# A change to a kernel

A Trainium2 kernel in raw Bass. Each change is traced through the code before it is run; then its result is given, and at the end why.

## The inputs

From the reference program:

~~~python
kernel_name = 'mk_recurrent_d1_jaxref_r8_fd75f4'
~~~

The reference program's inputs, by name, type and shape:

~~~text
L0_attn_hidden: float32 [2, 1024, 128]
L0_attn_norm1_w: float32 [128]
L0_attn_norm2_w: float32 [128]
L0_attn_g_wq: float32 [128, 128]
L0_attn_g_kv_down: float32 [128, 32]
L0_attn_g_k_up: float32 [32, 32]
L0_attn_g_v_up: float32 [32, 32]
L0_attn_g_wo: float32 [128, 128]
L0_attn_l_wq: float32 [128, 128]
L0_attn_l_wk: float32 [128, 32]
L0_attn_l_wv: float32 [128, 32]
L0_attn_l_wo: float32 [128, 128]
L0_ffn_router_weight: float32 [8, 128]
L0_ffn_router_bias: float32 [8]
L0_ffn_gate_up_proj: float32 [8, 512, 128]
L0_ffn_gate_up_proj_bias: float32 [8, 512]
L0_ffn_down_proj: float32 [8, 128, 256]
L0_ffn_down_proj_bias: float32 [8, 128]
~~~

## The kernel

This version passes the check below. Parts that the changes do not touch are left out, as marked.

~~~python
import math
import concourse.bass as bass
from concourse import mybir
from contextlib import ExitStack
B, S, D = 2, 1024, 128
T = S // 128
H, KVH, HD = 16, 4, 8
J = H // KVH
WIN = 32
E, I = 8, 256
TOPK = 4
LIMIT, ALPHA = 7.0, 1.702
LN_EPS, RMS_EPS = 1e-5, 1e-6
# ... lines 14 to 19 stand in the diff
MAGIC = float(0x5F3759DF)
ROOT = 64.0 / 9.0
CH = 512
NCH = S // CH
IT = I // 128
WSCALE = 32.0
FAR = 32768.0
ACC = WSCALE * WSCALE
SILU_MAX = ALPHA * LIMIT / (1.0 + math.exp(-ALPHA * LIMIT))
HU = NCH * E * IT
DOWN_LAG = 3
FIRST_LOCAL, SECOND_LOCAL = 14, 72
PAIR_HALVES = 14
UNITS = [(b, t, kt) for b in range(B) for t in range(T) for kt in [t] + list(range(t))]
NU, NG = len(UNITS), len(UNITS) // B
ENDS = {u: UNITS[u][0] * T + UNITS[u][1] for u in range(NU) if u + 1 == NU or UNITS[u + 1][:2] != UNITS[u][:2]}
KEPT_BUSY = 8
LAG = 2
CLEARED, BANDED = (12, 17, 19, 23), 25
TURNS = {}
for end, tile in sorted(ENDS.items()):
    TURNS[max([end + 4] + [step + 2 * LAG + 1 for step in TURNS])] = tile
STAGES = [(b, ph) for ph in ("g", "l") for b in range(B)]
BETWEEN = range(1, 6)
HT = T // 2
HH = HT * HEADS
BLK = S // WIN
# ... lines 47 to 58 stand in the diff
NGUW = E
def schedule():
    def spread(main, side):
        out, at = [], 0
        for i, m in enumerate(main):
            to = (i + 1) * len(side) // len(main)
            out += [m] + side[at:to]
            at = to
        return out
    def Q(qh, first="stats", last="kz"):
        return [("Q", qh, k) for k in Q_STEPS[Q_STEPS.index(first):Q_STEPS.index(last) + 1]]
    def R(b, first="compare", last="wT1"):
        return [("R", b, k) for k in R_STEPS[R_STEPS.index(first):R_STEPS.index(last) + 1]]
    def G(lo, hi):
        return [("G", u) for u in range(lo, hi)]
    steps = []
# ... lines 75 to 81 stand in the diff
        for i, group in enumerate(groups):
            between[at + i] += group
# ... lines 84 to 90 stand in the diff
    taken = {0, 1, 5}
    for u, (b, t, kt) in enumerate(UNITS):
        tensor[max(u - 1, 0)] += 86 if t == kt else 0
    for end in ENDS:
        vector[end + 2] += 69
    for turn in TURNS:
        for i, (pe_load, dve_load) in enumerate(((45, 55), (11, 29), (30, 29))):
            tensor[turn + LAG * i] += pe_load
            vector[turn + LAG * i] += dve_load
    def room(items, at):
        used = {}
        for step in items:
            k = step[-1]
            while k in TENSOR_LOAD and (at in taken or tensor[at] + TENSOR_LOAD[k] > TENSOR_ROOM) or vector[at] + VECTOR_LOAD[k] > VECTOR_ROOM:
                at += 1
            if k in TENSOR_LOAD:
                taken.add(at)
            tensor[at] += TENSOR_LOAD.get(k, 0)
            vector[at] += VECTOR_LOAD[k]
            between[at].append(step)
            used[k] = at
            at += 2 if k == "norm" else 1
        return used
# ... lines 114 to 120 stand in the diff
            between[body["copies"] + 3] += Q(qh, "kz")
        free, emptied = body["project1"] + 1, body["rotate"]
        if qh in (3, 5):
            room(R(qh // 4, "wT0"), body["project1"] + 4)
    room(Q(6, "stats", "norm"), 65)
    for b, at in ((0, 8), (1, 36)):
        room(R(b, "compare", "weigh"), at)
    for u in range(NU + 2):
        steps += [("G", u)] + sorted(between[u], key=lambda step: step[-1] in TENSOR_LOAD)
    halves = 2 * (B * HU + DOWN_LAG)
    beside = [[] for _ in range(halves)]
    tail = [[("G", u)] + between[u] for u in range(NU + 2, max(TURNS) + 2 * LAG + 1)]
    for i, group in enumerate(tail):
        beside[1 + i * FIRST_LOCAL // len(tail)] += group
    for i, step in enumerate(Q(6, "xT", "kz") + Q(7)):
        beside[3 + 2 * i].append(step)
    for r in range(NPAIRS):
# ... lines 138 to 142 left out
        beside[at + 8].append(("L", r, "turn"))
        beside[at + 11].append(("L", r, "turn back"))
# ... lines 145 to 151 left out
    for n in range(B * HU + DOWN_LAG):
        for half in range(2):
            steps += [("F", n, half)] + beside[2 * n + half]
    steps += [("Y", B * NCH - 1, 0), ("Y", B * NCH - 1, 1), ("O", B * NCH - 1)]
    return steps
def gated_attention_moe_kernel(nc, hidden, n1, n2, g_wq, g_kvd, g_ku, g_vu, g_wo, l_wq, l_wk, l_wv, l_wo,
# ... lines 158 to 160 left out
    ACT = mybir.ActivationFunctionType
    AXX = mybir.AxisListType.X
    SCHEDULE = schedule()
    ctx = ExitStack()
    with ctx:
        def sb(name, shape, dt=fp32):
            return ctx.enter_context(nc.sbuf_tensor(name, shape, dt))
        def sem(name):
            return ctx.enter_context(nc.semaphore(name))
        k32 = sb("k32", [128, c32.shape[1]])
        ident = k32[:, 0:128]
        earlier = k32[:, 128:192]
        rope = {"g": k32[:, 192:320], "l": k32[:, 320:448]}
        on = sb("on", [128, 2, 128])
        wq_in = {"g": on[:, 0, :], "l": on[:, 1, :]}
        wkv_in = sb("wkv_in", [128, 2 * KVH * HD])
        kvd = sb("kvd", [128, 32])
# ... lines 178 to 187 stand in the diff
        guh = sb("guh", [128, 4 * E, 128], fp16)
        gul = sb("gul", [128, 4 * E, 128], fp16)
        dnT = sb("dnT", [128, 2 * E, D])
        dnb = sb("dnb", [E, D])
        xs = sb("xs", [128, B, T, D])
        x = sb("x", [128, B, T, D])
        xT = sb("xT", [128, HT * 128])
        xh = sb("xh", [128, B, S], fp16)
        xl = sb("xl", [128, B, S], fp16)
        xsq = sb("xsq", [128, HT, D])
        wide = xsq[:, 0:2, :].rearrange("p a b -> p (a b)")[:, 0:128 + WIN]
        stats = sb("stats", [128, HT, 6])
        mv = sb("mv", [128, HT, 2])
        rs = sb("rs", [128, 2, 4, HT])
        ntmp = sb("ntmp", [128, 2, HH])
        qk = sb("qk", [128, HH, HD])
        rot = sb("rot", [128, HH, HD])
# ... lines 205 to 214 left out
        P = sb("P", [128, 4, KVH * 512])
        vb = sb("vb", [128, B, BLK, KVH * VW])
        far = sb("far", [128, 128], fp16)
# ... lines 218 to 221 left out
        lg = sb("lg", [128, B, T, E])
# ... lines 223 to 238 left out
        ps = ctx.enter_context(nc.psum_tensor("ps", [128, 4096], fp32))
        def bank(i, n=1):
            return ps[:, i * 512:(i + n) * 512]
        PAIR = [bank(0, 2), bank(2, 2), bank(4, 2)]
        OB = bank(6)
        SIDE = bank(7)
        TURN = bank(3)
        LS = [bank(0), bank(1)]
        LO = bank(2)
        LOH = KVH * VW
        RING = [bank(4), bank(5), bank(6)]
        Y = bank(7)
        def local_p(lt):
            n = lt % 4
            at = (n % 2) * 4 * J * QW
            return P[:, n // 2, at:at + 4 * J * QW].rearrange("p (a j q) -> p a j q", a=4, j=J)
        def chain_bank(step):
# ... lines 256 to 263 stand in the diff
        s_gw = [sem(f"gate_up_weights_loaded_{i}") for i in range(E // 2)]
        s_ffn = sem("ffn_inputs_loaded")
        s_zero = sem("pads_written")
        s_band = sem("local_mask_written")
        s_vz = sem("v_blocks_cleared")
        s_vb = [sem(f"v_blocks_loaded_{b}") for b in range(B)]
        s_pw = sem("prep_product")
        s_pe_ = sem("prep_evacuated")
        s_tp = sem("ffn_weight_transposed")
        s_te = sem("ffn_weight_hi_written")
        s_tl = sem("ffn_weight_lo_written")
        s_x = [sem(f"x_loaded_{i}") for i in range(2 * B)]
        s_link = sem("vector_step")
        s_plink = sem("pool_step")
        s_xn = sem("normed")
        s_xtp = sem("x_transposed")
        s_xts = sem("xT_written")
        s_xh = sem("x_hi_written")
        s_xl = sem("x_lo_written")
        s_prj = sem("projected")
        s_pev = sem("projection_evacuated")
        s_sq = sem("squares_done")
        s_cos = sem("rope_cos_done")
        s_sin = sem("rope_sin_done")
        s_rot = sem("rotated")
# ... lines 289 to 295 stand in the diff
        s_cw = sem("combine_done")
        s_wtp = sem("combine_transposed")
        s_wts = sem("wT_written")
        s_wst = sem("combine_stored")
        s_wb = [sem(f"combine_broadcast_{i}") for i in range(2)]
        s_sc = sem("scores_done")
        s_ex = sem("exp_done")
        s_pv = sem("pv_done")
        s_lsc = sem("local_scores_done")
        s_lex = sem("local_exp_done")
        s_lpv = sem("local_pv_done")
        s_o = sem("o_evacuated")
        s_ot = sem("o_transposed")
        s_on = sem("o_normalised")
        s_ont = sem("on_transposed")
        s_ons = sem("onT_written")
        s_wo = sem("wo_done")
# ... lines 313 to 328 left out
        def _(sp):
# ... lines 330 to 333 left out
            for dst, src in ((kvd[:, :], g_kvd), (k32[:, :], c32), (kvu[:, 0:32], g_ku), (kvu[:, 32:64], g_vu),
                             (norm_w["g"][:, :], n1.rearrange("(p o) -> p o", o=1)), (wq_in["g"], g_wq),
                             (rw_in[:, :], r_w), (rb[:, :], r_b.rearrange("(o e) -> o e", o=1).to_broadcast([128, E]))):
                sp.dma_start(dst, src).then_inc(s_prep, 16)
# ... lines 338 to 341 left out
            for dst, src in ((gub_in[:, :], gu_b.rearrange("e (m j) -> (e m) j", j=128)), (dnb[:, :], dn_b),
                             (dn_in, dn_w.rearrange("e d i -> d e i"))):
                sp.dma_start(dst, src).then_inc(s_ffn, 16)
            for dst, src in ((norm_w["l"][:, :], n2.rearrange("(p o) -> p o", o=1)), (wo["g"][:, :], g_wo),
                             (wq_in["l"], l_wq), (wkv_in[:, 0:32], l_wk), (wkv_in[:, 32:64], l_wv), (wo["l"][:, :], l_wo)):
                sp.dma_start(dst, src).then_inc(s_att, 16)
# ... lines 348 to 357 left out
            def broadcast(g, half):
# ... lines 359 to 362 left out
                sp.dma_start(wb[:, es, :], w_dram[b, es, c * CH:(c + 1) * CH].rearrange("(o e) s -> o e s", o=1)
                             .to_broadcast([128, E // 2, CH])).then_inc(s_wb[half], 16)
            def qkv(qh, k):
                q, h = divmod(qh, 2)
                b, ph = STAGES[q]
                if k == "turn":
# ... lines 369 to 375 left out
                if k == "kz" and ph == "l":
# ... lines 377 to 384 left out
            def router(b, k):
                if k == "wT1":
# ... lines 387 to 404 left out
            steps = {"Q": qkv, "R": router, "F": ffn, "O": result}
            for kind, *args in SCHEDULE:
                if kind in steps:
                    steps[kind](*args)
            sp.wait_ge(s_st, B * NCH * 16)
        @block.tensor
        def _(pe):
# ... lines 412 to 415 left out
            side_read = [(s_pe_, 6)]
            def side_bank(read, count):
                pe.wait_ge(*side_read[0])
                side_read[0] = (read, count)
# ... lines 420 to 428 left out
            nc.tensor.transpose(SIDE[0:32, 0:128], kvd[:, :], ident).then_inc(s_pw, 1)
            nc.tensor.transpose(SIDE[:, 192:192 + E], rw_in[:, :], ident[0:E, 0:E]).then_inc(s_pw, 1)
            def first_weights():
                pe.wait_ge(s_pe_, 2)
                nc.tensor.matmul(SIDE[:, 128:192], kvdT[:, :], kvu[:, :], start=True, stop=True).then_inc(s_pw, 1)
            def weights(n):
                if n < NGUW:
                    pe.wait_ge(s_gw[n // 2], 16)
                if n == NGUW:
                    pe.wait_ge(s_ffn, 3 * 16)
                    pe.wait_ge(s_pe_, 4)
                    nc.tensor.transpose(SIDE[:, 256:256 + 4 * E], gub_in[:, :], ident[0:4 * E, 0:4 * E]).then_inc(s_pw, 1)
                if n >= NW:
                    return
                if n >= 3:
                    pe.wait_ge(s_te, n - 2)
                for i in range(4):
                    m = 4 * n + i
                    src = gu_in[:, m, :] if m < 4 * E else dn_in[:, (m - 4 * E) // IT, ((m - 4 * E) % IT) * 128:((m - 4 * E) % IT + 1) * 128]
                    last = nc.tensor.transpose(RING[n % 3][:, i * 128:(i + 1) * 128], src, ident)
                last.then_inc(s_tp, 1)
            def keep_busy(n):
                if n == 0:
                    pe.wait_ge(s_te, 1)
                    pe.wait_ge(s_zero, 7)
                    pe.wait_ge(s_pev, 2)
                nc.tensor.matmul(PAIR[0][:, 512:1024], far[:, :], guh[:, 0:4, :], start=True, stop=True)
# ... lines 456 to 462 stand in the diff
                    else:
                        pe.wait_ge(s_x1, b * T + (h + 1) * HT)
                    if 1 <= qh < 6:
                        side_bank(s_xts, qh + 1)
                    if qh >= 6:
                        value_bank_evacuated()
                        tokens_out[0] = qh + 1
                    for i in range(HT):
                        last = nc.tensor.transpose(XT[:, i * 128:(i + 1) * 128], x[:, b, h * HT + i, :], ident)
                    last.then_inc(s_xtp, 1)
                if k in ("project0", "project1"):
                    i = int(k[-1])
                    if i == 0:
                        pe.wait_ge(s_xts, qh + 1)
                        if qh == 0:
                            pe.wait_ge(s_pe_, 4)
                        if qh == 4:
                            pe.wait_ge(s_pe_, 7)
                    if 1 <= qh < 6:
                        side_bank(s_pev, 2 * qh + i + 1)
# ... lines 483 to 499 stand in the diff
                    if i == 0:
                        pe.wait_ge(s_cw, b + 1)
                    side_bank(s_wts, 2 * b + i + 1)
                    for j in range(HT):
                        last = nc.tensor.transpose(SIDE[0:E, j * 128:(j + 1) * 128], cw[:, i * HT + j, :], ident)
                    last.then_inc(s_wtp, 1)
            def scores(u):
                b, t, kt = UNITS[u]
                if kt == t:
# ... lines 509 to 515 stand in the diff
                banks = [PAIR[(2 * u + c // 2) % 3][:, (c % 2) * 512:(c % 2 + 1) * 512] for c in range(KVH)]
                for part in range(2):
                    if 2 * u + part > 2:
                        pe.wait_ge(s_ex, 2 * u + part - 2)
                    if kt == t:
                        queries = later[:, :].rearrange("p (o q) -> p o q", o=1).to_broadcast([128, J, 128])
                        for c in (2 * part, 2 * part + 1):
                            nc.tensor.matmul(banks[c], far[:, :], queries, start=True, stop=False)
                for c in range(KVH):
                    last = nc.tensor.matmul(banks[c], kT[32 * c:32 * c + 32, b, kt * 128:(kt + 1) * 128],
                                            qT[32 * c:32 * c + 32, b, :, t * 128:(t + 1) * 128], start=kt != t, stop=True)
                    if c % 2 == 1:
                        last.then_inc(s_sc, 1)
            def pv(u):
                b, t, kt = UNITS[u]
                p = b * T + t
                first = kt == t
                if first and p >= 1:
# ... lines 534 to 539 left out
            def o_transpose(p, at):
                if chain_bank(at) is SIDE:
                    side_bank(s_on, p + 1)
# ... lines 543 to 549 left out
            def on_transpose(p, at):
                if chain_bank(at) is SIDE:
                    side_bank(s_ons, p + 1)
# ... lines 553 to 556 left out
            def project_out(p, at):
                if chain_bank(at) is SIDE:
                    side_bank(s_x1, p + 1)
# ... lines 560 to 574 left out
            def local_scores(lt, half):
# ... lines 576 to 588 left out
                band = outside[:, :].rearrange("p (o q) -> p o q", o=1).to_broadcast([128, J, QW])
                for i in range(2):
                    nc.tensor.matmul(s[:, i * J * QW:(i + 1) * J * QW], far[:, :], band, start=True, stop=False)
# ... lines 592 to 595 left out
            def local_pv(r):
# ... lines 597 to 602 left out
                o = [LO[i * LOH:(i + 1) * LOH, :].rearrange("p (j q) -> p j q", q=128) for i in range(2)]
# ... lines 604 to 615 left out
            def local_step(r, k):
# ... lines 617 to 619 left out
                if k == "turn":
# ... lines 621 to 625 left out
                if k == "turn back":
# ... lines 627 to 635 left out
            def ffn(n, part):
# ... lines 637 to 639 left out
                def hidden(quarter, m, done):
                    if m >= 3:
                        pe.wait_ge(s_gs if (m - 3) % 2 == 0 else s_us, (m - 3) // 2 + 1)
                    for w, src in ((guh, xh), (guh, xl), (gul, xh)):
                        last = nc.tensor.matmul(RING[m % 3], w[:, 4 * e + quarter, :], src[:, b, x0:x0 + CH],
                                                start=(w, src) == (guh, xh), stop=w is gul)
# ... lines 646 to 671 left out
            def y_back(g, k):
                if k == 1:
# ... lines 674 to 676 left out
                    for i in range(CH // 128):
                        last = nc.tensor.transpose(LO[:, i * 128:(i + 1) * 128], yT[:, i * 128:(i + 1) * 128], ident)
                    last.then_inc(s_yt, 1)
            steps = {"P": first_weights, "Q": qkv, "R": router, "G": global_step, "S": local_scores, "L": local_step, "F": ffn, "Y": y_back,
                     "W": weights, "K": keep_busy}
            for kind, *args in SCHEDULE:
                if kind in steps:
                    steps[kind](*args)
        @block.scalar
        def _(act):
            def weights(n):
                if n >= NW:
                    return
                act.wait_ge(s_tp, n + 1)
                if n < NGUW:
                    nc.scalar.activation(gu_scaled[:, n, :], RING[n % 3], ACT.Copy, scale=WSCALE)
                    nc.scalar.activation(guh[:, 4 * n:4 * n + 4, :].rearrange("p a b -> p (a b)"), RING[n % 3], ACT.Copy,
                                         scale=WSCALE).then_inc(s_te, 1)
                else:
                    m = 4 * (n - NGUW)
                    nc.scalar.activation(dnT[:, m:m + 4, :].rearrange("p a b -> p (a b)"), RING[n % 3], ACT.Copy,
                                         scale=1.0 / (ALPHA * ACC)).then_inc(s_te, 1)
            def qkv(qh, k):
                q, h = divmod(qh, 2)
                b, ph = STAGES[q]
                banks = q_banks(qh)
                if k == "xT":
                    if qh in BETWEEN:
                        return
# ... lines 706 to 712 stand in the diff
                    act.wait_ge(s_pev, 2)
                    nc.scalar.activation(sq[:, :, :], qk[:, :, :], ACT.Square).then_inc(s_sq, 1)
                if k == "project0" and ph == "g":
                    act.wait_ge(s_xts, qh + 1)
                    nc.scalar.activation(xh[:, b, h * HT * 128:(h + 1) * HT * 128], xT[:, :], ACT.Copy, scale=WSCALE).then_inc(s_xh, 1)
            def router(b, k):
                if k == "rank":
                    act.wait_ge(s_lx, b + 1)
                    if b > 0:
                        act.wait_ge(s_wts, 2 * b)
                    nc.scalar.activation(cw[:, :, :], lg[:, b, :, :], ACT.Exp).then_inc(s_le, 1)
            def global_step(u):
                if 0 <= u < NU:
                    for part in range(2):
                        act.wait_ge(s_sc, 2 * u + part + 1)
                        if part == 0 and u >= 4:
                            act.wait_ge(s_pv, u - 3)
                        nc.scalar.activation(P[:, u % 4, part * 1024:(part + 1) * 1024], PAIR[(2 * u + part) % 3], ACT.Exp,
# ... lines 731 to 741 left out
            def local_step(r, k):
                if k == "values":
                    act.wait_ge(s_lpv, r + 1)
                    act.wait_ge(s_ot, B * T + r - 2)
                    nc.scalar.activation(oT[:, r % 3, :], LO, ACT.Copy).then_inc(s_o, 1)
# ... lines 747 to 756 left out
            def y_back(g, k):
# ... lines 758 to 760 left out
                else:
# ... lines 762 to 767 left out
                    nc.scalar.activation(YS[c], LO, ACT.Tanh,
                                         scale=0.5).then_inc(s_yth, 1)
            steps = {"Q": qkv, "R": router, "G": global_step, "E": local_job, "L": local_step, "F": ffn, "Y": y_back, "W": weights}
            for kind, *args in SCHEDULE:
                if kind in steps:
                    steps[kind](*args)
        @block.gpsimd
        def _(pool):
# ... lines 776 to 787 left out
            def key_after_query():
                link(nc.gpsimd.memset(far[:, :], FAR))
                link(nc.gpsimd.affine_select(out=far[:, :], in_=far[:, :], compare_op=ALU.is_ge, fill=0.0, base=0,
                                             pattern=[[1, 128]], channel_multiplier=-1))
                nc.gpsimd.affine_select(out=far[:, :], in_=far[:, :], compare_op=ALU.is_ge, fill=0.0, base=0,
# ... lines 793 to 814 left out
            def qkv(qh, k):
                h, ph = qh % 2, STAGES[qh // 2][1]
                if k == "project1":
# ... lines 818 to 823 left out
                    cos = rope[ph][:, h * HT * HD:(h + 1) * HT * HD].rearrange("p (t o d) -> p t o d", t=HT, o=1) \
                        .to_broadcast([128, HT, HEADS, HD])
                    nc.gpsimd.tensor_tensor(heads(rot), heads(qk), cos, ALU.mult).then_inc(s_cos, 1)
                if k == "squares":
                    pool.wait_ge(s_cos, qh + 1)
                    pool.wait_ge(s_sin, 2 * qh + 2)
                    nc.gpsimd.tensor_tensor(rot[:, :, :], rot[:, :, :], rtmp[:, :, :], ALU.add).then_inc(s_rot, 1)
# ... lines 831 to 835 left out
            def low_weights(n):
                pool.wait_ge(s_te, n + 1)
                nc.gpsimd.tensor_tensor(gul[:, 4 * n:4 * n + 4, :].rearrange("p a b -> p (a b)"), gu_scaled[:, n, :],
                                        guh[:, 4 * n:4 * n + 4, :].rearrange("p a b -> p (a b)"), ALU.subtract).then_inc(s_tl, 1)
            steps = {"Q": qkv, "G": global_step, "V": low_weights}
            for kind, *args in SCHEDULE:
                if kind in steps:
                    steps[kind](*args)
        @block.vector
        def _(dve):
# ... lines 846 to 850 left out
            def rsqrt(y, x, n, rounds=(0, 1)):
                t0, t1 = ntmp[:, 0, 0:n], ntmp[:, 1, 0:n]
                if 0 in rounds:
                    link(nc.vector.tensor_scalar(y.bitcast(i32), x.bitcast(i32), -0.5, MAGIC, ALU.mult, ALU.add))
                    link(nc.vector.scalar_tensor_tensor(t0, y, -0.5, y, ALU.mult, ALU.mult))
                    link(nc.vector.tensor_tensor(t1, t0, x, ALU.mult))
                    link(nc.vector.scalar_tensor_tensor(y, t1, 1.5, y, ALU.add, ALU.mult))
                if 1 in rounds:
                    link(nc.vector.tensor_tensor(t0, y, y, ALU.mult))
                    link(nc.vector.tensor_tensor(t1, t0, x, ALU.mult))
                    link(nc.vector.scalar_tensor_tensor(t0, t1, -10.0 / 3.0, t1, ALU.add, ALU.mult))
                    link(nc.vector.scalar_tensor_tensor(y, t0, 5.0, y, ALU.add, ALU.mult))
            def bcast(ap, n):
                m = ap.shape[1]
                return ap.rearrange("p (m o) -> p m o", o=1).to_broadcast([128, m, n])
            def projection_weights(ph):
                return nc.vector.tensor_scalar(wproj[ph][:, 0:H * HD].rearrange("p (j c d) -> p j c d", j=J, c=KVH),
                                               wq_in[ph].rearrange("p (c j d) -> p j c d", j=J, c=KVH),
                                               norm_w[ph][:, 0:1], None, ALU.mult)
            def weights(n):
                if n == NW:
                    dve.wait_ge(s_pw, 4)
                    bT = SIDE[:, 256:256 + 4 * E].rearrange("p (e m) -> p e m", m=4)
                    nc.vector.tensor_scalar(gub[:, :, 0:IT], bT[:, :, 0:IT], ALPHA, None, ALU.mult).then_inc(s_pe_, 1)
                    nc.vector.tensor_scalar(gub[:, :, IT:2 * IT], bT[:, :, IT:2 * IT], ACC, ACC, ALU.mult, ALU.add).then_inc(s_pe_, 1)
                    dve.wait_ge(s_att, 6 * 16)
                    projection_weights("l")
                    nc.vector.tensor_scalar(wproj["l"][:, H * HD:PROJ], wkv_in[:, :], norm_w["l"][:, 0:1], None, ALU.mult) \
                        .then_inc(s_pe_, 1)
            def qkv(qh, k):
                q, h = divmod(qh, 2)
                b, ph = STAGES[q]
                banks = q_banks(qh)
                ts = range(h * HT, (h + 1) * HT)
                if k == "stats" and ph == "g":
                    dve.wait_ge(s_x[qh], 16)
                    for i, t in enumerate(ts):
                        last = nc.vector.bn_stats(stats[:, i, :], xs[:, b, t, :])
                    link(last)
                    for i in range(HT):
                        last = nc.vector.bn_aggr(mv[:, i, :], stats[:, i, :])
                    link(last)
                    link(nc.vector.tensor_scalar(rs[:, qh % 2, 2, :], mv[:, :, 1], LN_EPS, ROOT, ALU.add, ALU.mult))
                    link(nc.vector.reciprocal(rs[:, qh % 2, 3, :], rs[:, qh % 2, 2, :]))
                    link(nc.vector.tensor_tensor(rs[:, qh % 2, 3, :], rs[:, qh % 2, 3, :], mv[:, :, 1], ALU.mult))
                    link(nc.vector.tensor_scalar(rs[:, qh % 2, 3, :], rs[:, qh % 2, 3, :], ROOT * ROOT, ROOT * RMS_EPS, ALU.mult, ALU.add))
                if k == "std" and ph == "g":
                    rsqrt(rs[:, qh % 2, 0:2, :].rearrange("p a t -> p (a t)"), rs[:, qh % 2, 2:4, :].rearrange("p a t -> p (a t)"), 2 * HT)
                if k == "norm" and ph == "g":
                    for i, t in enumerate(ts):
                        last = nc.vector.tensor_scalar(x[:, b, t, :], xs[:, b, t, :], mv[:, i, 0:1], rs[:, qh % 2, 0, i:i + 1],
                                                       ALU.subtract, ALU.mult)
                    last.then_inc(s_xn, 1)
                if k == "stats" and ph == "l":
                    s4 = xsq[:, :, :]
                    xx = x[:, b, h * HT:(h + 1) * HT, :]
                    dve.wait_ge(s_x1, b * T + (h + 1) * HT)
                    dve.wait_ge(s_band, 4)
                    link(nc.vector.tensor_tensor(s4, xx, xx, ALU.mult))
                    link(nc.vector.tensor_reduce(rs[:, qh % 2, 2, :], s4, AXX, ALU.add))
                    link(nc.vector.tensor_scalar(rs[:, qh % 2, 3, :], rs[:, qh % 2, 2, :], ROOT / D, ROOT * RMS_EPS, ALU.mult, ALU.add))
                if k == "std" and ph == "l":
                    rsqrt(rs[:, qh % 2, 1, :], rs[:, qh % 2, 3, :], HT)
# ... lines 914 to 920 stand in the diff
                if k in ("project0", "project1"):
                    i = int(k[-1])
                    if qh == 0:
                        dve.wait_ge(s_zero, 5)
# ... lines 925 to 933 stand in the diff
                                            r.rearrange("p (t o q) -> p t o q", o=1, q=1).to_broadcast([128, 2, KVH, HD]), ALU.mult) \
                        .then_inc(s_pev, 1)
                if k in ("swap", "squares"):
                    w = 0 if k == "swap" else 1
                    if qh > 0 and w == 0:
                        dve.wait_ge(s_rot, qh)
                    dve.wait_ge(s_pev, 2 * qh + 2)
                    sin = rope[ph][:, (T + h * HT) * HD:(T + (h + 1) * HT) * HD].rearrange("p (t o d w) -> p t o d w", t=HT, o=1, w=2)
                    q5 = qk[:, :, :].rearrange("p (t h) (d w) -> p t h d w", t=HT, w=2)
                    r5 = rtmp[:, :, :].rearrange("p (t h) (d w) -> p t h d w", t=HT, w=2)
                    nc.vector.tensor_tensor(r5[:, :, :, :, w], q5[:, :, :, :, 1 - w],
                                            sin[:, :, :, :, w].to_broadcast([128, HT, HEADS, HD // 2]), ALU.mult).then_inc(s_sin, 1)
                if k == "squares":
                    dve.wait_ge(s_sq, qh + 1)
                    link(nc.vector.tensor_reduce(msq[:, :], sq[:, :, :], AXX, ALU.add))
                if k == "newton1":
                    c = ROOT / (QKSCALE * QKSCALE)
                    link(nc.vector.tensor_scalar(msq[:, :], msq[:, :], c / HD, c * RMS_EPS, ALU.mult, ALU.add))
                    rsqrt(rn[:, :], msq[:, :], HH, (0,))
                if k == "newton2":
                    rsqrt(rn[:, :], msq[:, :], HH, (1,))
                if k == "rotate":
                    dve.wait_ge(s_rot, qh + 1)
                    link(nc.vector.tensor_tensor(rot[:, :, :], rot[:, :, :], bcast(rn[:, :], HD), ALU.mult))
                if k == "split":
                    if qh > 0:
                        for t in range(HT):
                            dve.wait_ge(s_turn[(qh - 1) % 2 * HT + t], 16 * ((qh - 1) // 2 + 1))
                    link(nc.vector.tensor_copy(stk[:, :, 0, :], rot[:, :, :]))
                    link(nc.vector.tensor_tensor(stk[:, :, 3, :], rot[:, :, :], stk[:, :, 0, :], ALU.subtract))
                if k == "copies":
                    st = stk[:, :, :, :].rearrange("p (t h) w d -> p t h w d", t=HT)
                    for w in range(2):
                        nc.vector.tensor_copy(st[:, :, 0:H, 1 + w, :], st[:, :, 0:H, 3 * w, :])
# ... lines 968 to 979 stand in the diff
            def router(b, k):
# ... lines 981 to 987 stand in the diff
                    nc.vector.tensor_tensor(cube(gt), other, mine, ALU.is_gt)
                    link(nc.vector.tensor_tensor(cube(eq), other, mine, ALU.is_equal))
                if k == "max":
                    link(nc.vector.tensor_reduce(mx[:, 0, :], lg[:, b, :, :], AXX, ALU.max))
                    nc.vector.tensor_tensor(lg[:, b, :, :], lg[:, b, :, :], bcast(mx[:, 0, :], E), ALU.subtract).then_inc(s_lx, 1)
                if k == "rank":
                    before = earlier.rearrange("p (o e) -> p o e", o=1).to_broadcast([128, T, E * E])
                    rows = eq.rearrange("p (t e) -> p t e", t=T)
                    link(nc.vector.tensor_tensor(rows, rows, before, ALU.mult))
                    link(nc.vector.tensor_tensor(gt, gt, eq, ALU.add))
                if k == "choose":
                    link(nc.vector.tensor_reduce(rank[:, :], gt.rearrange("p (a f) -> p a f", f=E), AXX, ALU.add))
                    dve.wait_ge(s_le, b + 1)
                    cwf = cw[:, :, :].rearrange("p t e -> p (t e)")
                    link(nc.vector.scalar_tensor_tensor(cwf, rank[:, :], TOPK - 0.5, cwf, ALU.is_lt, ALU.mult))
                if k == "weigh":
                    link(nc.vector.tensor_reduce(mx[:, 0, :], cw[:, :, :], AXX, ALU.add))
                    link(nc.vector.reciprocal(mx[:, 1, :], mx[:, 0, :]))
                    nc.vector.tensor_tensor(cw[:, :, :], cw[:, :, :], bcast(mx[:, 1, :], E), ALU.mult).then_inc(s_cw, 1)
                if k in ("wT0", "wT1"):
                    i = int(k[-1])
                    dve.wait_ge(s_wtp, 2 * b + i + 1)
                    nc.vector.tensor_copy(wT[:, b, i * HT * 128:(i + 1) * HT * 128], SIDE[0:E, :]).then_inc(s_wts, 1)
            def o_normalise(p, at):
# ... lines 1012 to 1014 left out
                nc.vector.tensor_tensor(on[:, p % 2, :].rearrange("p (c j d) -> p j c d", c=KVH, j=J), o[:, :, :, 0:HD],
                                        rec[:, p % 2, :].rearrange("p (j c o) -> p j c o", j=J, o=1).to_broadcast([128, J, KVH, HD]),
# ... lines 1017 to 1020 left out
            def residual(p, at):
                dve.wait_ge(s_wo, p + 1)
                xt = x[:, p // T, p % T, :]
                nc.vector.tensor_tensor(xt, chain_bank(at)[:, 128:256], xt, ALU.add).then_inc(s_x1, 1)
# ... lines 1025 to 1035 left out
            def local_step(r, k):
                p = B * T + r
                b, t0 = divmod(2 * r, T)
                if k == "turn":
# ... lines 1040 to 1042 left out
                    for i in range(2):
                        last = nc.vector.tensor_tensor(on[:, i, :].rearrange("p (c j d) -> p j c d", c=KVH, j=J), o[:, :, i, :, 0:HD],
                                                       rec[:, i, :].rearrange("p (j c o) -> p j c o", j=J, o=1).to_broadcast([128, J, KVH, HD]),
                                                       ALU.mult)
                    last.then_inc(s_on, 1)
                if k == "turn back":
                    dve.wait_ge(s_ont, p + 1)
                    nc.vector.tensor_copy(onT[:, :, :].rearrange("p a b -> p (a b)"), TURN[:, 0:256]).then_inc(s_ons, 1)
                if k == "project":
                    dve.wait_ge(s_wo, p + 1)
                    xt = x[:, b, t0:t0 + 2, :].rearrange("p a d -> p (a d)")
                    nc.vector.tensor_tensor(xt, TURN[:, 256:512], xt, ALU.add).then_inc(s_x1, 1)
            def ffn(n, part):
                if n < B * HU and part == 1:
# ... lines 1057 to 1062 left out
                    nc.vector.tensor_scalar(up[:, n % 4, :], RING[(2 * n + 1) % 3], gub[:, e, IT + i:IT + i + 1], ACC * (1.0 + LIMIT),
                                            ALU.add, ALU.min).then_inc(s_us, 1)
# ... lines 1065 to 1072 left out
                    dve.wait_ge(s_gw_, m + 1)
                    dve.wait_ge(s_us, m + 1)
                    nc.vector.scalar_tensor_tensor(up[:, m % 4, :], up[:, m % 4, :], ACC * (1.0 - LIMIT), a, ALU.max, ALU.mult).then_inc(s_a, 1)
            def y_back(g, k):
                if k == 1:
                    c = g % NCH
                    dve.wait_ge(s_yth, g + 1)
                    y = YS[c]
                    nc.vector.scalar_tensor_tensor(y, y, 1.0, LO, ALU.add, ALU.mult).then_inc(s_yd, 1)
            def result(g):
                b, c = divmod(g, NCH)
                ts = slice(c * CH // 128, (c + 1) * CH // 128)
                part = lambda a: a.rearrange("p t d -> p (t d)")
                y = YS[c]
                dve.wait_ge(s_x1, B * T + (b * T + (c + 1) * CH // 128) // 2)
                dve.wait_ge(s_yd, g + 1)
                link(nc.vector.scalar_tensor_tensor(y, y, 0.5, part(x[:, b, ts, :]), ALU.mult, ALU.mult))
                nc.vector.tensor_tensor(y, y, part(xs[:, b, ts, :]), ALU.add).then_inc(s_out, 1)
# ... lines 1091 to 1097 stand in the diff
            steps = {"P": first_weights, "Q": qkv, "R": router, "G": global_step, "L": local_step, "F": ffn, "Y": y_back,
                     "W": weights, "O": result}
            for kind, *args in SCHEDULE:
                if kind in steps:
                    steps[kind](*args)
_INS = ["L0_attn_hidden", "L0_attn_norm1_w", "L0_attn_norm2_w", "L0_attn_g_wq", "L0_attn_g_kv_down", "L0_attn_g_k_up",
        "L0_attn_g_v_up", "L0_attn_g_wo", "L0_attn_l_wq", "L0_attn_l_wk", "L0_attn_l_wv", "L0_attn_l_wo",
        "L0_ffn_router_weight", "L0_ffn_router_bias", "L0_ffn_gate_up_proj", "L0_ffn_gate_up_proj_bias",
        "L0_ffn_down_proj", "L0_ffn_down_proj_bias"]
def _constants():
    import numpy as np
    f = np.float32
    parts = [np.eye(128, dtype=f), np.tile(np.tril(np.ones((E, E), f), -1).reshape(1, -1), (128, 1))]
    for base in (1000000.0, 10000.0):
        inv = (f(1.0) / f(base) ** (np.arange(0, HD, 2, dtype=f) / f(HD))).astype(f)
        ang = np.arange(S, dtype=f)[:, None] * inv[None, :]
        cos, sin = np.cos(ang), np.sin(ang)
# ... lines 1115 to 1132 left out
~~~

## The check

Each version is built for the chip and then run in the instruction-level simulator with its race detector on. The run must end, and the outputs must be finite and agree with the reference within bounds. A version can fail by a data race, a semaphore race, a deadlock, NaN or inf, wrong values, a read of memory that it has not written, or a refusal by the build. The simulator fills memory that was never written with NaN and refuses most reads of bytes that still belong to an earlier tile. The race detector takes semaphore waits and drains, with what follows from them, as order. Queue order serves between TensorE's matmuls and transposes, except in the row-tile case below; on another engine it does not order a compute instruction's write after an earlier compute instruction's read, whatever the distance. It also counts as data races, when nothing orders them, two engines on one PSUM bank and 32-partition quadrant, reads included; two matmuls from different row tiles of one tiling mode into one bank and quadrant; and two Pool instructions in which different Q7 cores both read or both write the same 16 partitions, the cores being counted from each operand's start partition. A wait on an engine's compute instruction covers its earlier compute instructions. Most reads of SBUF or PSUM bytes last written under another tensor's name are refused, padding included.

## Change 1, to the kernel above

~~~diff
--- before.py
+++ after.py
@@ -14,6 +14,7 @@
 HEADS = H + KVH
 QK = HEADS * HD
 PROJ = QK + KVH * HD
+COLUMNS = {"g": PROJ + E, "l": PROJ}
 PARTS = 4
 QKSCALE = 64.0
 EXP_SCALE = 1.0 / (QKSCALE * QKSCALE * HD ** 0.5)
@@ -47,12 +48,12 @@
 QW = 2 * WIN
 VW = 16
 NPAIRS = B * T // 2
-Q_STEPS = ("stats", "std", "norm", "xT", "project0", "project1", "logits", "swap", "squares", "newton1",
+Q_STEPS = ("stats", "std", "norm", "xT", "project0", "project1", "low", "swap", "squares", "newton1",
            "newton2", "rotate", "split", "copies", "turn", "kz")
 R_STEPS = ("compare", "max", "rank", "choose", "weigh", "wT0", "wT1")
-TENSOR_LOAD = {"xT": 45, "project0": 76, "project1": 76, "logits": 40, "wT0": 45, "wT1": 45}
+TENSOR_LOAD = {"xT": 45, "project0": 76, "project1": 76, "wT0": 45, "wT1": 45}
 VECTOR_LOAD = {"stats": 150, "std": 130, "norm": 111, "xT": 69, "project0": 70, "project1": 70, "swap": 50, "squares": 130,
-               "logits": 90, "newton1": 120, "newton2": 100, "rotate": 82, "split": 132, "copies": 95,
+               "low": 70, "newton1": 120, "newton2": 100, "rotate": 82, "split": 132, "copies": 95,
                "compare": 125, "max": 45, "rank": 125, "choose": 90, "weigh": 90, "wT0": 69, "wT1": 69}
 TENSOR_ROOM, VECTOR_ROOM = 110, 215
 NW = (4 * E + 2 * E) // 4
@@ -75,7 +76,7 @@
     weights = [("W", n) for n in range(NW + 1)]
     lows = [("V", n) for n in range(NGUW)]
     steps += Q(0, "stats", "std") + Q(0, "norm", "xT") + [("P",)] + Q(1, "stats", "stats") + Q(0, "project0", "project1")
-    steps += spread(Q(0, "swap", "squares") + Q(0, "logits", "logits") + Q(0, "newton1", "rotate"), weights[:NW])
+    steps += spread(Q(0, "swap", "squares") + Q(0, "newton1", "rotate"), weights[:NW])
     steps += Q(0, "split", "turn") + Q(1, "std", "norm") + weights[NW:] + [("K", n) for n in range(KEPT_BUSY)] + [("G", -1)] + Q(1, "xT", "xT")
     between = [[] for _ in range(max(TURNS) + 2 * LAG + 1)]
     def place(at, groups):
@@ -84,7 +85,7 @@
     def one_by_one(items):
         return [[item] for item in items]
     place(0, [Q(1, "project0", "project0"), Q(1, "project1", "project1"), Q(1, "swap", "squares"), Q(1, "newton1", "newton2"),
-              Q(1, "rotate", "rotate"), Q(1, "split", "split") + Q(1, "logits", "logits"), Q(1, "copies", "turn")])
+              Q(1, "rotate", "rotate"), Q(1, "split", "split") + Q(1, "low", "low"), Q(1, "copies", "turn")])
     for i, low in enumerate(lows):
         place(12 + 3 * i, [[low]])
     tensor, vector = [0] * len(between), [0] * len(between)
@@ -114,7 +115,7 @@
     free, emptied = 7, 0
     for qh, earliest in ((2, 7), (3, 7), (4, 29), (5, 45)):
         head = room(Q(qh, "stats", "norm"), max(free, earliest))
-        body = room(Q(qh, "xT", "project1") + (Q(qh, "logits", "logits") if qh < 4 else []) + Q(qh, "swap", "copies"),
+        body = room(Q(qh, "xT", "project1") + (Q(qh, "low", "low") if qh < 4 else []) + Q(qh, "swap", "copies"),
                     max(head["norm"] + 2, emptied, 39 if qh == 4 else 0))
         between[body["copies"]] += Q(qh, "turn", "turn")
         if qh >= 4:
@@ -178,10 +179,9 @@
         kvdT = sb("kvdT", [32, 128])
         kvu = sb("kvu", [32, 2 * KVH * HD])
         norm_w = {"g": sb("n1w", [128, 1]), "l": sb("n2w", [128, 1])}
-        wproj = {"g": sb("wproj_g", [128, PROJ]), "l": sb("wproj_l", [128, PROJ])}
+        wproj = {"g": sb("wproj_g", [128, PROJ + E]), "l": sb("wproj_l", [128, PROJ])}
         wo = {"g": sb("wo_g", [128, D]), "l": sb("wo_l", [128, D])}
         rw_in = sb("rw_in", [E, D])
-        rwT = sb("rwT", [128, E])
         rb = sb("rb", [128, E])
         gub_in = sb("gub_in", [4 * E, 128])
         gub = sb("gub", [128, E, 2 * IT])
@@ -256,8 +256,8 @@
             return SIDE if step < NU + 2 else TURN
         def q_banks(qh):
             if qh == 0:
-                return [bank(0), bank(1), bank(2), bank(3)]
-            return [SIDE if qh < 6 else LO] * 4
+                return [bank(0), bank(1), bank(2)]
+            return [SIDE if qh < 6 else LO] * 3
         w_dram = nc.dram_tensor("combine_rows", [B, E, S], fp32, kind="Internal").ap()
         s_prep = sem("projection_weights_loaded")
         s_att = sem("attn_weights_loaded")
@@ -289,7 +289,6 @@
         s_stk = sem("parts_stacked")
         s_turn = [sem(f"parts_transposed_{t}") for t in range(T)]
         s_kz = sem("k_blocks_written")
-        s_lg = sem("logits_done")
         s_lgs = sem("logits_written")
         s_lx = sem("logits_shifted")
         s_le = sem("logits_exp")
@@ -456,7 +455,7 @@
             def qkv(qh, k):
                 q, h = divmod(qh, 2)
                 b, ph = STAGES[q]
-                XT, PR0, PR1, LG = q_banks(qh)
+                XT, PR0, PR1 = q_banks(qh)
                 if k == "xT":
                     if ph == "g":
                         pe.wait_ge(s_xn, qh + 1)
@@ -483,17 +482,11 @@
                     if qh >= 6:
                         value_bank_evacuated()
                         heads_out[0] = 2 * qh + i + 1
+                    n = COLUMNS[ph]
                     for j in range(2):
-                        last = nc.tensor.matmul((PR0, PR1)[i][:, j * PROJ:(j + 1) * PROJ], xT[:, (2 * i + j) * 128:(2 * i + j + 1) * 128],
+                        last = nc.tensor.matmul((PR0, PR1)[i][:, j * n:(j + 1) * n], xT[:, (2 * i + j) * 128:(2 * i + j + 1) * 128],
                                                 wproj[ph][:, :], start=True, stop=True)
                     last.then_inc(s_prj, 1)
-                if k == "logits" and ph == "g":
-                    if qh > 0:
-                        side_bank(s_lgs, qh + 1)
-                    for i in range(HT):
-                        last = nc.tensor.matmul(LG[:, i * E:(i + 1) * E], xT[:, i * 128:(i + 1) * 128], rwT[:, :],
-                                                start=True, stop=True)
-                    last.then_inc(s_lg, 1)
             def router(b, k):
                 if k in ("wT0", "wT1"):
                     i = int(k[-1])
@@ -509,7 +502,7 @@
                     pe.wait_ge(s_turn[t], 16 * (b + 1))
                 if u == 0:
                     pe.wait_ge(s_pev, 2)
-                    pe.wait_ge(s_lgs, 1)
+                    pe.wait_ge(s_lgs, 2)
                     pe.wait_ge(s_zero, 7)
                 if u == 1:
                     pe.wait_ge(s_te, NW)
@@ -706,7 +699,6 @@
                     act.wait_ge(s_xtp, qh + 1)
                     if qh > 0:
                         act.wait_ge(s_prj, 2 * qh)
-                        act.wait_ge(s_lg, min(qh, 2 * B))
                         act.wait_ge(s_xl, min(qh, 2 * B))
                     nc.scalar.activation(xT[:, :], banks[0], ACT.Copy).then_inc(s_xts, 1)
                 if k == "project1" and qh == 0:
@@ -914,7 +906,6 @@
                 if k == "xT" and qh in BETWEEN:
                     dve.wait_ge(s_xtp, qh + 1)
                     dve.wait_ge(s_prj, 2 * qh)
-                    dve.wait_ge(s_lg, min(qh, 2 * B))
                     dve.wait_ge(s_xh, min(qh, 2 * B))
                     dve.wait_ge(s_xl, min(qh, 2 * B))
                     nc.vector.tensor_copy(xT[:, :], banks[0]).then_inc(s_xts, 1)
@@ -925,9 +916,13 @@
                     if ph == "l" and h == 0:
                         dve.wait_ge(s_pv, (b + 1) * NG)
                     dve.wait_ge(s_prj, 2 * qh + i + 1)
-                    src = banks[1 + i][:, 0:2 * PROJ].rearrange("p (t n) -> p t n", t=2)
+                    n = COLUMNS[ph]
+                    src = banks[1 + i][:, 0:2 * n].rearrange("p (t n) -> p t n", t=2)
                     r = rs[:, qh % 2, 1, 2 * i:2 * i + 2]
                     t = h * HT + 2 * i
+                    if ph == "g" and qh > 0:
+                        nc.vector.tensor_tensor(lg[:, b, t:t + 2, :], src[:, :, PROJ:n],
+                                                rb[:, :].rearrange("p (o e) -> p o e", o=1).to_broadcast([128, 2, E]), ALU.add).then_inc(s_lgs, 1)
                     nc.vector.tensor_tensor(qk[:, 2 * i * HEADS:(2 * i + 2) * HEADS, :].rearrange("p (t a) d -> p t (a d)", t=2),
                                             src[:, :, 0:QK], bcast(r, QK), ALU.mult)
                     nc.vector.tensor_tensor(v[:, b, t:t + 2, :, 0:HD], src[:, :, QK:PROJ].rearrange("p t (c d) -> p t c d", c=KVH),
@@ -968,12 +963,12 @@
                         last = nc.vector.tensor_copy(st[:, :, H:HEADS, 1 + w, :], st[:, :, H:HEADS, 3 - 3 * w, :])
                     last.then_inc(s_stk, 1)
                 if ph == "g":
-                    if k == ("turn" if qh == 0 else "logits"):
-                        dve.wait_ge(s_lg, qh + 1)
-                        rbb = rb[:, :].rearrange("p (o e) -> p o e", o=1).to_broadcast([128, HT, E])
-                        nc.vector.tensor_tensor(lg[:, b, h * HT:(h + 1) * HT, :], banks[3][:, 0:HT * E].rearrange("p (t e) -> p t e", e=E),
-                                                rbb, ALU.add).then_inc(s_lgs, 1)
-                    if k == ("turn" if qh == 0 else "logits"):
+                    if k == "turn" and qh == 0:
+                        src = ps[:, 512:1536].rearrange("p (a n) -> p a n", a=2)[:, :, 0:2 * COLUMNS["g"]].rearrange("p a (t n) -> p a t n", t=2)
+                        rbb = rb[:, :].rearrange("p (o q e) -> p o q e", o=1, q=1).to_broadcast([128, 2, 2, E])
+                        nc.vector.tensor_tensor(lg[:, 0, 0:HT, :].rearrange("p (a t) e -> p a t e", a=2), src[:, :, :, PROJ:PROJ + E], rbb,
+                                                ALU.add).then_inc(s_lgs, 2)
+                    if k == ("turn" if qh == 0 else "low"):
                         dve.wait_ge(s_xh, qh + 1)
                         at = slice(h * HT * 128, (h + 1) * HT * 128)
                         nc.vector.scalar_tensor_tensor(xl[:, b, at], xT[:, :], WSCALE, xh[:, b, at], ALU.mult, ALU.subtract).then_inc(s_xl, 1)
@@ -981,7 +976,7 @@
                 lgf = lg[:, b, :, :].rearrange("p t e -> p (t e)")
                 gt, eq = pair_gt[:, :], pair_eq[:, :]
                 if k == "compare":
-                    dve.wait_ge(s_lgs, 2 * b + 2)
+                    dve.wait_ge(s_lgs, 4 * b + 4)
                     mine = bcast(lgf, E).rearrange("p (t e) f -> p t e f", t=T)
                     other = lg[:, b, :, :].rearrange("p t (o e) -> p t o e", o=1).to_broadcast([128, T, E, E])
                     cube = lambda a: a.rearrange("p (t e f) -> p t e f", t=T, e=E)
@@ -1091,7 +1086,7 @@
             def first_weights():
                 dve.wait_ge(s_pw, 2)
                 nc.vector.tensor_copy(kvdT[:, :], SIDE[0:32, 0:128]).then_inc(s_pe_, 1)
-                nc.vector.tensor_copy(rwT[:, :], SIDE[:, 192:192 + E]).then_inc(s_pe_, 1)
+                nc.vector.tensor_copy(wproj["g"][:, PROJ:PROJ + E], SIDE[:, 192:192 + E]).then_inc(s_pe_, 1)
                 projection_weights("g").then_inc(s_pe_, 1)
                 dve.wait_ge(s_pw, 3)
                 nc.vector.tensor_scalar(wproj["g"][:, H * HD:PROJ], SIDE[:, 128:192], norm_w["g"][:, 0:1], None, ALU.mult).then_inc(s_pe_, 1)
~~~

### Trace

1. The hunks in order.
   - `COLUMNS = {"g": PROJ + E, "l": PROJ}` is new.
   - `Q_STEPS` and the load tables lose "logits" and gain "low", which has only a vector load.
   - The prologue drops `Q(0, "logits", "logits")`. `place` and `room` use "low".
   - `wproj["g"]` grows by E columns and `rwT` goes.
   - `q_banks` returns three banks: banks 0, 1, 2 for `qh == 0`, otherwise SIDE or LO.
   - `s_lg` goes, with its ACT and DVE waits before `xT` is rewritten.
   - The PE projection has `n` columns per tile, and the PE logits matmuls go.
   - `scores` at `u == 0` waits `s_lgs` 2.
   - DVE adds `rb` in `project0/1` for `qh > 0`, and at "turn" for `qh == 0`.
   - `compare` waits `4 * b + 4`.
   - `first_weights` copies the router columns into `wproj["g"]`.

2. Sizes. HEADS = 20, QK = 160, PROJ = 128 + 32 + 32 = 192, and COLUMNS["g"] = 200. Two tiles take 400 fp32 columns, below the 512 of a bank. SBUF gains 32 bytes per partition in `wproj_g` and loses 32 with `rwT`. Space closes.

3. Do the new weight columns have a writer before PE reads them? The copy to `wproj["g"][:, 192:200]` is the second `s_pe_` increment. `projection_weights` writes 0:128 as the third, and the `tensor_scalar` writes 128:192 as the fourth. PE at `qh == 0` has `pe.wait_ge(s_pe_, 4)` before its projection, so all 200 columns are written. They are unscaled by `norm_w`, as `rwT` was. The logits add does not multiply by `r`, so the value is still xT times the router weight plus bias.

4. Counts of `s_lgs`. Stages 0 to 3 are "g". `qh` 0 adds 2 in one instruction, and `qh` 1, 2, 3 add one per project step: 2 + 2 = 4 for batch 0, then 8 for batch 1. `compare` waits 4 and 8. `scores(0)` waits 2, which the `qh` 0 add supplies. These agree.

5. The removed `s_lg` waits protected `xT` from being overwritten while the logits matmuls read it. Those matmuls are now part of the projection, and `act.wait_ge(s_prj, 2 * qh)` or `dve.wait_ge(s_prj, 2 * qh)` stands before the rewrite. For `qh` 1 that is 2, both projections of half 0. The wait closes this.

6. SIDE reuse for `qh` 1 to 3. PE takes `side_bank(s_pev, 2 * qh + i + 1)`, so the next SIDE user waits for that `s_pev` value. DVE issues the logits add before the `qk` multiply and the `v` multiply that increments `s_pev`. A wait on an engine's compute instruction covers its earlier compute instructions, so the SIDE read is finished before reuse.

7. The "low" step. It waits `s_xh` for `qh + 1` and writes `xl`, reading `xT`. The next `xT` rewrite waits `s_xl` for `min(qh, 4)`. In `place(0, ...)`, `Q(1, "low", "low")` comes in the sixth group, at step 5, before stage 2 starts at 7 or later. "low" is not in `TENSOR_LOAD`, so `room` indexes only `VECTOR_LOAD`, where it is present. No cycle appears.

8. The deferred read for `qh == 0`. The code is `src = ps[:, 512:1536]...[:, :, 0:400]`, split into two tiles of 200, columns 192:200. It therefore reads bank 1 columns 192:200 and 392:400, and the same in bank 2. The shape is [128, 2, 2, 8] on both inputs, three free dims, with one PSUM input and `rb` in SBUF. The operands are legal. The products are complete, because DVE waited `s_prj` 1 and 2 in its earlier project steps.

9. Who rewrites banks 1 and 2 before that read? The prologue order is Q0 "split" to "turn", Q1 "std" and "norm", `W` 12, eight `K` steps, `G` -1, Q1 "xT", then `G` 0. `scores(0)` is guarded by `s_lgs` 2. However, the `K` steps come first, and `keep_busy` writes `PAIR[0][:, 512:1024]`. `PAIR[0]` is `bank(0, 2)`, so that slice is columns 512 to 1023, exactly bank 1. All 512 columns are written with `start=True`, by `far` against four 128-column blocks of `guh`.

10. Which waits stand before the first `K`? They are `s_te` 1, `s_zero` 7 and `s_pev` 2. `s_pev` reaches 2 with the `v` multiply of `project1` for `qh` 0. On DVE that precedes swap, squares, newton1, newton2, rotate, split, copies and turn. The logits add is at "turn", after all of those, so `s_pev` 2 does not cover it. Before the change, bank 1 held only the projection, and the logits had bank 3, so `s_pev` 2 was sufficient for this matmul.

11. Could another PE wait order it? PE does nothing in Q0 after `project1` up to `K` except `weights`. Those calls wait `s_gw`, `s_ffn` 48, `s_pe_` 4 and `s_te` up to 9 (n = 11 gives n - 2). `s_te` comes from ACT. The ACT weights wait `s_tp`, which PE raises, and the ACT steps of Q0 wait `s_xtp`, `s_xts` and `s_pev` 2. None depends on the DVE "turn". `W` 12 returns on PE at `if n >= NW: return`.

12. Could `s_zero` 7 carry the order? Its increments are in left-out lines. Its name is "pads_written". The printed waits on `s_lgs`, whose increment the "turn" add makes, are only in `scores` and `compare`. The printed Pool steps for Q0 wait at most on `s_cos` and `s_sin` values produced before "turn". No printed line makes the seventh pad write depend on the logits add.

13. The bank 1 matmul and the DVE add are therefore unordered. Trip `K` 0 can overwrite columns 192:200 and 392:400 while DVE is still in newton or split. PE needs only the transposes and ACT copies, while DVE must also wait for Pool's rotation. If the matmul lands first, tiles 0 and 1 get wrong logits. If the two overlap, they share a bank and quadrant, which the Trainium skill's PSUM page says hardware does not arbitrate. Bank 2 has no such writer until `scores(0)`, whose `s_lgs` 2 wait closes it.

14. Weighing. Sizes, counts, the `xT` guards and SIDE reuse hold. The fault is `keep_busy` writing bank 1 with only `s_pev` 2 against the late logits read. The detector judges by waits, so the pair is unordered on every schedule. Wrong routing weights would follow only as a consequence. The forecast is a data race between PE and DVE on PSUM bank 1.

Verdict before the run: it fails with a data race (chance of passing: 5 in 100).

### Result

The version failed with a data race.

~~~text
PsumBankConflict: PSUM bank conflict (core 0): PE WRITE(ps) and the earlier DVE READ(ps) both use PSUM bank 1, partitions 0-31, and nothing orders them: the earlier instruction is DVE instruction #64 and engine PE is only synchronized with DVE instructions through #44.
Prior Instruction I-3620 : DVE TensorTensor out=[dt.float32@lg_set:[[128, 128], [1, 32]]] in=[dt.float32@ps_set+704:[[4096, 128], [512, 2], [200, 2], [1, 8]], dt.float32@rb_set:[[8, 128], [0, 2], [0, 2], [1, 8]]] op=AluOpType.add  update:S[logits_written]+=2
Current Instruction I-304 :  PE Matmult wait:S[projection_evacuated]>=2 out=[dt.float32@ps_set+512:[[4096, 128], [1, 512]]] in=[dt.float16@guh_set:[[4096, 128], [1, 512]], dt.float16@far_set:[[128, 128], [1, 128]]] start_tensor_calc=True stop_tensor_calc=True tile_size=(128, 128) tile_position=(0, 0) 
~~~

## Trying a fix

Steps 9, 10 and 13 found this: PE I-304 is trip 0 of `keep_busy`, on bank 1 behind `s_pev` 2 (DVE #44), while DVE #64, I-3620, reads column 704 = 512 + 192. Bank 3, which `LG` no longer occupies, separates them without delaying the filler behind `s_lgs`.

~~~diff
--- before.py
+++ after.py
@@ -452,5 +452,5 @@
                     pe.wait_ge(s_zero, 7)
                     pe.wait_ge(s_pev, 2)
-                nc.tensor.matmul(PAIR[0][:, 512:1024], far[:, :], guh[:, 0:4, :], start=True, stop=True)
+                nc.tensor.matmul(PAIR[1][:, 512:1024], far[:, :], guh[:, 0:4, :], start=True, stop=True)
             def qkv(qh, k):
                 q, h = divmod(qh, 2)
~~~

`PAIR[1][:, 512:1024]` is bank 3. `q_banks(0)` now ends at bank 2, the weight ring uses banks 4 to 6, and `TURN` comes much later. The next writer is `scores(0)` on PE itself, starting with full-height matmuls, and it still waits for `s_lgs` 2 before touching banks 1 and 2. No count or wait changes, so no deadlock arises. The remaining risk is an unprinted user of bank 3 or a second fault hidden by the first. Chance of passing: 88 in 100.

The patched version passed the check.

The run confirms that bank 3 is free for this filler matmul and that no second fault was hidden; the patched version was not run on a chip. The patch cures the fault: the write no longer meets the late logits read, no wait is added, and nothing of the change is given up. Bank 0 would serve too, since PE waited for `s_xts` 1 before `project0`. A wait on `s_lgs` 2 in `keep_busy` would instead hold the filler until "turn".

## Why change 1 failed

A wait that frees a PSUM bank for a new writer must cover the last read of that bank in the 32-partition quadrants it writes, whatever columns that read takes. In `keep_busy` the wait on `s_pev` 2 covered it before the change, because bank 1 then held only the projection and the logits lay in bank 3.

A chip could be harmed, depending on timing: the Trainium skill's PSUM page says that a PE write and a VectorE read of one bank and quadrant at once collide. A matmul landing first would destroy the logits.

The trace in hindsight. The forecast was right. Step 10 decided it: `s_pev` 2 comes from the `v` multiply, while the logits read waits for "turn"; step 9 had placed the `keep_busy` matmul exactly on bank 1.

Step 4's "Stages 0 to 3" is wrong as worded: the halves `qh` 0 to 3 are "g", while `STAGES` has only its entries 0 and 1 in "g"; the counts hold. Step 7's "stage 2" likewise means the half `qh` 2. Step 13's "only the transposes and ACT copies" leaves out `s_zero` 7 and `s_pev` 2, which step 10 lists.

Step 12 rested partly on left-out lines, since the increments of `s_zero` are not printed. The message settles that doubt, because with all of PE's waits counted the logits read is still not covered. The wrong logits of step 13 were not observed: the run stopped at the bank conflict. The patched version passed, which bears out that bank 2 needs no guard beyond the wait in `scores(0)`.

To carry over. When a change packs a second result into a PSUM bank and reads it later than the first, list every later writer of that bank, filler matmuls included, and check that its waits, with what follows from them, cover the new last read rather than the old one.
